# A change to a kernel

A Trainium2 kernel in raw Bass. Each change is traced through the code before it is run; then its result is given, and at the end why.

## The inputs

From the reference program:

~~~python
kernel_name = 'mk_xattn_ffn_d1_seqx_r8_2d0b1d'
~~~

The reference program's inputs, by name, type and shape:

~~~text
x: float32 [64, 64, 256]
ctx_2048: float32 [64, 64, 256]
_lenS2: int32 [64]
L0_xattn_w_q: float32 [256, 256]
L0_xattn_b_q: float32 [256]
L0_xattn_w_k: float32 [256, 256]
L0_xattn_b_k: float32 [256]
L0_xattn_w_v: float32 [256, 256]
L0_xattn_b_v: float32 [256]
L0_xattn_w_k_img: float32 [256, 256]
L0_xattn_b_k_img: float32 [256]
L0_xattn_w_v_img: float32 [256, 256]
L0_xattn_b_v_img: float32 [256]
L0_xattn_w_o: float32 [256, 256]
L0_xattn_b_o: float32 [256]
L0_xattn_g_q: float32 [256]
L0_xattn_g_k: float32 [256]
L0_xattn_g_k_img: float32 [256]
L0_ffn_gate_w: float32 [32, 256]
L0_ffn_Rg: float32 [128, 256]
L0_ffn_Ru: float32 [128, 256]
L0_ffn_Rd: float32 [128, 176]
L0_ffn_Ug: float32 [32, 128, 128]
L0_ffn_Cg: float32 [32, 176, 128]
L0_ffn_Uu: float32 [32, 128, 128]
L0_ffn_Cu: float32 [32, 176, 128]
L0_ffn_Ud: float32 [32, 128, 128]
L0_ffn_Cd: float32 [32, 256, 128]
L0_ffn_s_Rg: float32 [128, 256]
L0_ffn_s_Ug: float32 [128, 128]
L0_ffn_s_Cg: float32 [352, 128]
L0_ffn_s_Ru: float32 [128, 256]
L0_ffn_s_Uu: float32 [128, 128]
L0_ffn_s_Cu: float32 [352, 128]
L0_ffn_s_Rd: float32 [128, 352]
L0_ffn_s_Ud: float32 [128, 128]
L0_ffn_s_Cd: float32 [256, 128]
~~~

## The kernel

This version passes the check below. Parts that the changes do not touch are left out, as marked.

~~~python
from contextlib import ExitStack
import numpy as np
import concourse.bass as bass
from concourse import mybir
F32 = mybir.dt.float32
BF16 = mybir.dt.bfloat16
I32 = mybir.dt.int32
U32 = mybir.dt.uint32
ALU = mybir.AluOpType
ACT = mybir.ActivationFunctionType
AX = mybir.AxisListType
P = 128
BATCH, SEQ, DIM = 64, 64, 256
TOKENS = BATCH * SEQ
TILES = TOKENS // P
CH = DIM // P
HEADS, HD = 16, 16
PAIRS = HEADS // 2
GROUPS, GH = 2, 4
EXPERTS, TOPK = 32, 4
# ... lines 21 to 26 stand in the diff
SPAD = SCH * P
CAP = TOKENS + P
ETILES = (TOKENS * TOPK + EXPERTS * (P - 1)) // P + 1
DUMP = EXPERTS * CAP
FULL = TOKENS * TOPK // P
SPARE = ETILES - FULL
LN_EPS, RMS_EPS = 1e-5, 1e-6
ROW = DIM + 1
RAW = 2 * (RANK + INNER) + RANK + DIM
def live(i, n):
    return not isinstance(i, int) or 0 <= i < n
def past(i, k):
    return not isinstance(i, int) or i >= k
# ... lines 40 to 53 left out
def build(nc, a):
    ctx = ExitStack()
    with ctx:
        def sb(name, shape, dt=F32):
            return ctx.enter_context(nc.sbuf_tensor(name, shape, dt))
        def ps(name, shape):
            return ctx.enter_context(nc.psum_tensor(name, shape, F32))
# ... lines 61 to 68 left out
        ident = sb("ident", [P, P])
        tri = sb("tri", [P, P])
        ones = sb("ones", [P, P])
        tri_h = sb("tri_h", [P, P], BF16)
        ones_h = sb("ones_h", [P, P], BF16)
        headmask = sb("headmask", [P, GH])
        eiota = sb("eiota", [P, EXPERTS])
        ebase = sb("ebase", [P, EXPERTS])
        mhalf = sb("mhalf", [P, 2])
        wq = sb("wq", [P, CH, DIM])
        wkv = sb("wkv", [P, CH, 2 * DIM])
        wo = sb("wo", [P, CH, DIM])
        bq = sb("bq", [P, DIM])
        bk = sb("bk", [P, DIM])
        bo = sb("bo", [P, DIM])
        bv = sb("bv", [P, CH])
        gq = sb("gq", [P, CH])
# ... lines 86 to 92 stand in the diff
        down_w = sb("down_w", [P, EXPERTS, DIM])
        sup_w = sb("sup_w", [P, 2, SPAD])
        sdown_w = sb("sdown_w", [P, DIM])
# ... lines 96 to 108 stand in the diff
        def entries(engine, part, first, count, top, why):
            src = part[0:1, first:first + count] if isinstance(first, int) else part[0:1, bass.ds(first, count)]
            return nc.values_load_multi_w_load_instructions(
                src, engines=[engine], min_val=0, max_val=top, skip_runtime_bounds_check_because=why)[1]
        with ExitStack() as cx:
            def asb(name, shape, dt=F32):
                return cx.enter_context(nc.sbuf_tensor(name, shape, dt))
            def asem(name):
                return cx.enter_context(nc.semaphore(name))
            assert EXPERTS == TILES
            raw = asb("raw", [P, 2, RAW])
            o_ug, o_cg, o_uu, o_cu = 0, RANK, RANK + INNER, 2 * RANK + INNER
            o_ud, o_cd = 2 * (RANK + INNER), 2 * (RANK + INNER) + RANK
            sraw = asb("sraw", [P, 3 * RANK + 2 * SHARED + DIM])
            s_ug, s_cg, s_uu, s_cu = 0, RANK, RANK + SHARED, 2 * RANK + SHARED
            s_ud, s_cd = 2 * (RANK + SHARED), 2 * (RANK + SHARED) + RANK
# ... lines 125 to 172 left out
            s_ps = bank03[:, 0:GROUPS, :]
            kv_ps = bank03[:, 2, :]
            qkt_ps = bank03[:, 3, :].rearrange("p (c t) -> p c t", c=2 * CH)
            y_ps = bank4[:, DIM:2 * DIM]
            pt_ps = bank4[:, :].rearrange("p (c t) -> p c t", c=4)
            r_ps = bank5[:, 480:480 + EXPERTS]
            c_ps = bank5[:, 448:448 + EXPERTS]
            o_ps = bank5[:, 0:PAIRS * 2 * (HD + 1)].rearrange("p (g r d) -> p g r d", g=PAIRS, r=2)
            x2t_ps = bank6[:, 0:DIM]
            rgl_ps = bank6[:, 0:DIM + EXPERTS]
            xnt_ps = bank7[:, 0:DIM].rearrange("p (c t) -> p c t", c=CH)
            q_ps = bank7[:, 0:DIM]
            up_ps = bank7[:, 0:2 * INNER]
            down_ps = bank6[:, 0:DIM]
            ld_x, ld_ctx, ld_xres, v2_in, st_x1, st_x2t, sc_out = (
                [asem(f"{n}{k}") for k in range(2)]
                for n in ("ld_x", "ld_ctx", "ld_xres", "v2_in", "st_x1", "st_x2t", "sc_out"))
            ld_raw = [asem(f"ld_raw{k}") for k in range(2)]
            down_psum, down_kept, up_psum, up_kept = (asem(n) for n in ("down_psum", "down_kept", "up_psum", "up_kept"))
            st_fill = asem("st_fill")
            rows_done = asem("rows_done")
            ld_first, ld_next, ld_then, ld_shared = (
                asem(n) for n in ("ld_first", "ld_next", "ld_then", "ld_shared"))
# ... lines 196 to 201 stand in the diff
            xnt_psum, xnt_done, q_psum, kv_psum = (asem(n) for n in ("xnt_psum", "xnt_done", "q_psum", "kv_psum"))
            qb_done, kb_done, v_done, ssq_done, msq_done, rqk_done, kn_done = (
                asem(n) for n in ("qb_done", "kb_done", "v_done", "ssq_done", "msq_done", "rqk_done", "kn_done"))
            qkt_psum, ktm_done, s_psum, smax_done, ssub_done, prob_done = (
                asem(n) for n in ("qkt_psum", "ktm_done", "s_psum", "smax_done", "ssub_done", "prob_done"))
            pt_psum, pt0_done, pt1_done, o_psum, rsum_done, on_done, ot_psum, ot_done, y_psum, xrb_done, x1_done = (
                asem(n) for n in ("pt_psum", "pt0_done", "pt1_done", "o_psum", "rsum_done", "on_done", "ot_psum", "ot_done",
                                  "y_psum", "xrb_done", "x1_done"))
            ln2_st, ln2_mv, ln2_ve, ln2_rstd, xn2_done, x2t_psum, x2t_done = (
                asem(n) for n in ("ln2_st", "ln2_mv", "ln2_ve", "ln2_rstd", "xn2_done", "x2t_psum", "x2t_done"))
            rgu_psum, rgu_done, top_done, ntop_done, topi_done, topif_done, gexp_done, wden_done = (
                asem(n) for n in ("rgu_psum", "rgu_done", "top_done", "ntop_done", "topi_done",
                                  "topif_done", "gexp_done", "wden_done"))
            chosen_done, member_done, r_psum, rowof_done, picked_done, slotf_done, sloti_done, free_done = (
                asem(n) for n in ("chosen_done", "member_done", "r_psum", "rowof_done", "picked_done",
# ... lines 217 to 237 left out
            ld_no, found_done, found_psum = (asem(n) for n in ("ld_no", "found_done", "found_psum"))
            chain = asem("chain")
            def at_step(s, n):
                return isinstance(s, int) and s == n
            with nc.Block() as block:
                @block.sync
                def _(sp):
                    def constants(loads, done):
                        for tile, name in loads:
                            src = a[name].broadcast_to([P, DIM]) if name in ("bq", "bk", "bo") else a[name]
                            sp.dma_start(tile[:], src).then_inc(done, 16)
                    def body(s, ph):
                        i, b = s, ph % 2
                        if live(i, TILES):
                            if past(i, 2):
# ... lines 253 to 256 left out
                        if live(i, TILES):
                            if past(i, 2):
                                sp.wait_ge(kv_psum, i - 1)
                            src = ctx_t[i] if isinstance(i, int) else \
                                ctx_t[bass.ds(i, 1), :, :, :].rearrange("t p c k -> (t p) c k")
                            sp.dma_start(ctxt[:, b, :, :], src).then_inc(ld_ctx[b], 16)
# ... lines 263 to 265 left out
                        if live(i, TILES):
                            if past(i, 2):
# ... lines 268 to 274 left out
                        if live(i, TILES):
                            sp.wait_ge(v_done, i + 1)
                            if past(i, 2):
                                sp.wait_ge(o_psum, i - 1)
                            for n in range(2):
                                for r in range(2):
                                    sp.dma_start(v2[SEQ * r:SEQ * (r + 1), b, n, r, :, :],
                                                 v17[SEQ * n:SEQ * (n + 1), b, r, :, :]).then_inc(v2_in[b], 16)
                        i, b = s - 4, ph % 2
                        if live(i, TILES):
                            sp.wait_ge(x2t_done, i + 1)
                            sp.dma_start(at(xn2t_d, i), xn2t[:, b, :, :].rearrange("p c t -> p (c t)"))\
                                .then_inc(st_x2t[b], 16)
                        e, b = s, ph % 2
                        if live(e, EXPERTS):
                            if past(e, 2):
                                sp.wait_ge(up_psum, e - 1)
# ... lines 292 to 297 stand in the diff
                            sp.dma_start(srd_w[:, 0:2, :], a["srd"][0:2 * P].rearrange("(c p) r -> p c r", p=P))\
                                .then_inc(ld_shared, 16)
                            sp.dma_start(srd_w[0:SLAST, 2, :], a["srd"][2 * P:SHARED]).then_inc(ld_shared, 16)
                        if isinstance(s, int) and TILES <= s < TILES + 4:
                            n = SPARE * P // 4
                            k = s - TILES
                            sp.dma_start(xs_d[DUMP + k * n:DUMP + (k + 1) * n, :], a["spare"][k * n:(k + 1) * n])\
                                .then_inc(st_fill, 16)
# ... lines 306 to 311 stand in the diff
                        sp.wait_ge(st_x2t[k], 16 * TILES // 2)
                @block.tensor
                def _(pe):
                    def rank(s, ph):
                        i, b = s - 5, (ph - 5) % 2
                        if not live(i, TILES):
                            return
                        if live(s - 3, TILES):
                            pe.wait_ge(on_done, s - 2)
                        pe.wait_ge(member_done, i + 1)
                        nc.tensor.matmul(r_ps, tri_h[:, :], member[:, b, :], start=True, stop=True)
                        nc.tensor.matmul(c_ps, ones_h[:, :], member[:, b, :], start=True, stop=True).then_inc(r_psum, 1)
                    def p_turn(s, ph, r):
# ... lines 325 to 327 left out
                        if r == 0:
                            pe.wait_ge(prob_done, i + 1)
                            if past(i, 1):
# ... lines 331 to 333 left out
                        for k in range(4):
                            blk = 4 * r + k
                            m = nc.tensor.transpose(pt_ps[:, k, :], prob[:, b, blk, :], ident[:, :])
# ... lines 337 to 353 left out
                    def x_turn(s, ph):
# ... lines 355 to 360 left out
                        for c in range(CH):
                            m = nc.tensor.transpose(xnt_ps[:, c, :], xn1[:, b, c * P:(c + 1) * P], ident[:, :])
# ... lines 363 to 371 left out
                    def kv_in(s, ph):
# ... lines 373 to 377 left out
                        if past(i, 1):
# ... lines 379 to 384 left out
                    def qk_turn(s, ph):
# ... lines 386 to 390 left out
                        for c in range(CH):
                            nc.tensor.transpose(qkt_ps[:, c, :], qb[:, b, c * P:(c + 1) * P], ident[:, :])
                        for c in range(CH):
                            m = nc.tensor.transpose(qkt_ps[:, CH + c, :], kb[:, b, c * P:(c + 1) * P], ident[:, :])
                        m.then_inc(qkt_psum, 1)
                    def scores_ready(s, ph):
# ... lines 397 to 400 left out
                        if past(i, 1):
                            pe.wait_ge(ssub_done, i)
                    def scores(s, ph):
# ... lines 404 to 406 left out
                        for c in range(CH):
                            for n in range(2):
                                for g in range(GROUPS):
                                    feats = slice(64 * g, 64 * (g + 1))
# ... lines 411 to 414 left out
                    def x2_turn(s, ph):
# ... lines 416 to 419 left out
                        if past(i, 1):
# ... lines 421 to 423 left out
                        for c in range(CH):
                            m = nc.tensor.transpose(x2t_ps[:, c * P:(c + 1) * P], xn2[:, b, c * P:(c + 1) * P], ident[:, :])
# ... lines 426 to 434 left out
                    def o_turn(s, ph):
# ... lines 436 to 439 left out
                        for c in range(CH):
                            m = nc.tensor.transpose(pt_ps[:, c, :], on[:, b, c * P:(c + 1) * P], ident[:, :])
                        m.then_inc(ot_psum, 1)
                    def project(s, ph):
# ... lines 444 to 447 left out
                        for c in range(CH):
                            m = nc.tensor.matmul(y_ps, ot[:, b, c, :], wo[:, c, :], start=(c == 0), stop=(c == CH - 1))
                        m.then_inc(y_psum, 1)
                    def down_product(s, ph):
# ... lines 452 to 457 left out
                        nc.tensor.matmul(down_ps, raw[:, b, o_ud:o_ud + RANK], raw[:, b, o_cd:o_cd + DIM],
                                         start=True, stop=True).then_inc(down_psum, 1)
                    def up_products(s, ph):
# ... lines 461 to 465 left out
                        nc.tensor.matmul(up_ps[:, 0:INNER], raw[:, b, o_ug:o_ug + RANK],
                                         raw[:, b, o_cg:o_cg + INNER], start=True, stop=True)
                        nc.tensor.matmul(up_ps[:, INNER:2 * INNER], raw[:, b, o_uu:o_uu + RANK],
                                         raw[:, b, o_cu:o_cu + INNER], start=True, stop=True).then_inc(up_psum, 1)
                    def bias_product():
                        pe.wait_ge(set_up, 2 + CH)
                        pe.wait_ge(ld_then, 16 * len(loads_then))
                        for c in range(CH):
                            m = nc.tensor.matmul(bank4[:, 0:DIM], bv_cols[:, c, :], wo[:, c, :],
# ... lines 475 to 503 left out
                    for k in range(2):
                        m = nc.tensor.matmul(bank6[0:1, k * P:(k + 1) * P], found[:, k:k + 1],
                                             ident[:, :], start=True, stop=True)
                    m.then_inc(found_psum, 1)
                    pe.wait_ge(ld_shared, 4 * 16)
                    nc.tensor.matmul(bank03[:, 0, 0:SHARED], sraw[:, s_ug:s_ug + RANK], sraw[:, s_cg:s_cg + SHARED],
                                     start=True, stop=True)
                    nc.tensor.matmul(bank03[:, 1, 0:SHARED], sraw[:, s_uu:s_uu + RANK], sraw[:, s_cu:s_cu + SHARED],
                                     start=True, stop=True)
                    nc.tensor.matmul(bank03[:, 2, 0:DIM], sraw[:, s_ud:s_ud + RANK], sraw[:, s_cd:s_cd + DIM],
                                     start=True, stop=True).then_inc(sh_psum, 1)
                @block.scalar
                def _(act):
                    act.wait_ge(preset, 3)
                    def p_keep(s, ph, r, done):
# ... lines 519 to 522 left out
                        nc.scalar.activation(probt[:, b, 4 * r:4 * r + 4, :], pt_ps, ACT.Copy).then_inc(done, 1)
                    def body(s, ph):
# ... lines 525 to 527 left out
                        if live(i, TILES):
                            act.wait_ge(xnt_psum, i + 1)
                            nc.scalar.activation(xn1t[:, b, :, :], xnt_ps, ACT.Copy).then_inc(xnt_done, 1)
# ... lines 531 to 534 left out
                        if live(i, TILES):
                            act.wait_ge(qkt_psum, i + 1)
                            for c in range(CH):
                                nc.scalar.activation(qt[:, b, c, :], qkt_ps[:, c, :], ACT.Copy,
# ... lines 539 to 541 left out
                        if live(i, TILES):
                            kt = qkt_ps[:, CH:2 * CH, :].rearrange("p c (n k) -> p (c n) k", n=2)
                            for g in range(GH):
                                m = nc.scalar.activation(ktm[:, b, :, g, :], kt, ACT.Copy, scale=headmask[:, g:g + 1])
                            m.then_inc(ktm_done, 1)
                        p_keep(s, ph, 1, pt1_done)
                        if live(e, EXPERTS):
                            nc.scalar.activation(col(down_w, e), down_ps, ACT.Copy).then_inc(down_kept, 1)
                        i, b = s - 4, ph % 2
                        if live(i, TILES):
                            act.wait_ge(x2t_psum, i + 1)
                            if past(i, 2):
                                act.wait_ge(st_x2t[b], landed(i, 2, b) - 16)
                            nc.scalar.activation(xn2t[:, b, :, :].rearrange("p c t -> p (c t)"), x2t_ps,
                                                 ACT.Copy).then_inc(x2t_done, 1)
                        i, b = s - 1, (ph - 1) % 2
                        if live(i, TILES):
                            act.wait_ge(qb_done, i + 1)
                            if past(i, 1):
# ... lines 561 to 567 left out
                            if past(i, 2):
                                act.wait_ge(v2_in[b], landed(i, 2, b, 64) - 64)
                            nc.scalar.activation(
                                v17[:, b, :, :, 0:HD],
                                kv_ps[:, DIM:2 * DIM].rearrange("p (r g d) -> p r g d", r=2, g=PAIRS),
                                ACT.Copy).then_inc(v_done, 1)
                        i, b = s - 5, (ph - 5) % 2
                        if live(i, TILES):
# ... lines 576 to 581 left out
                            if past(i, 2):
                                act.wait_ge(sc_out[b], landed(i, 2, b, 64) - 64)
                            nc.scalar.activation(rgu[:, b, :, 0:DIM],
                                                 rgl[:, b, 0:DIM].unsqueeze(1).broadcast_to([P, TOPK, DIM]), ACT.Copy)
                            nc.scalar.activation(rgu[:, b, :, DIM:ROW].rearrange("p k o -> p (k o)"), col(names, i),
                                                 ACT.Copy).then_inc(rows_done, 1)
                        i, b = s - 3, (ph - 3) % 2
                        if live(i, TILES):
                            act.wait_ge(ot_psum, i + 1)
                            nc.scalar.activation(ot[:, b, :, :], pt_ps[:, 0:CH, :], ACT.Copy).then_inc(ot_done, 1)
# ... lines 592 to 595 left out
                        if live(i, TILES):
                            act.wait_ge(rgu_psum, i + 1)
                            if past(i, 2):
                                act.wait_ge(topi_done, i - 1)
                            nc.scalar.activation(rgl[:, b, :], rgl_ps, ACT.Copy).then_inc(rgu_done, 1)
                        if live(e, EXPERTS):
                            nc.scalar.activation(col(up_w, e), up_ps, ACT.Copy).then_inc(up_kept, 1)
# ... lines 603 to 609 left out
                def _(pool):
                    def scatter(s, ph, first, last):
# ... lines 612 to 614 left out
                        for k in range(first, last):
# ... lines 616 to 618 left out
                    def body(s, ph):
# ... lines 620 to 635 left out
                        if live(i, TILES):
                            if past(i, 2):
# ... lines 638 to 652 left out
                def _(dve):
# ... lines 654 to 664 left out
                    def slot_rows(s, ph):
# ... lines 666 to 669 left out
                        nc.vector.tensor_tensor(picked[:, b, :, :], chosen[:, b, :, :],
                                                rowof[:, b, :].unsqueeze(1).broadcast_to([P, TOPK, EXPERTS]),
                                                ALU.mult).then_inc(picked_done, 1)
# ... lines 673 to 675 left out
                        if past(i, 2):
# ... lines 677 to 695 left out
                    def norm1(s, ph):
                        i, b = s, ph % 2
                        if not live(i, TILES):
                            return
                        dve.wait_ge(ln1_rstd, i + 1)
                        nc.vector.tensor_scalar(xn1[:, b, :], xin[:, b, :], mean1[:, b, 0:1], rstd1[:, b, :],
                                                ALU.subtract, ALU.mult).then_inc(xn1_done, 1)
# ... lines 703 to 734 left out
                    def o_norm(s, ph):
# ... lines 736 to 742 left out
                        nc.vector.tensor_tensor(
                            ov, o_ps[:, :, :, 0:HD].rearrange("p g r d -> p (g r) d"),
                            rsum[:, b, :, :].rearrange("p g r -> p (g r)").unsqueeze(2).broadcast_to([P, HEADS, HD]),
                            ALU.mult).then_inc(on_done, 1)
                    def mean_square(s, ph):
# ... lines 748 to 751 left out
                        nc.vector.tensor_scalar(ssq[:, b, :], ssq[:, b, :], 1.0 / DIM, RMS_EPS, ALU.mult, ALU.add)\
                            .then_inc(msq_done, 1)
                    def k_norm(s, ph):
# ... lines 755 to 758 left out
                        nc.vector.tensor_scalar(kb[:, b, :], kb[:, b, :], rqk[:, b, 1:2], None, ALU.mult)\
                            .then_inc(kn_done, 1)
                    def gate_top(s, ph):
# ... lines 762 to 769 left out
                        nc.vector.tensor_scalar(ntop[:, b, :], top8[:, b, 0:1], -1.0, None, ALU.mult).then_inc(ntop_done, 1)
# ... lines 771 to 795 left out
                    def gate_weights(s, ph):
# ... lines 797 to 800 left out
                        nc.vector.scalar_tensor_tensor(out=wden[:, b, 0:1], in0=zsum[:, b, 0:1], scalar=1e-20,
                                                       in1=zsum[:, b, 1:2], op0=ALU.mult, op1=ALU.add)\
# ... lines 803 to 806 left out
                        nc.vector.tensor_scalar(col(weights, i), etop[:, b, :], wden[:, b, 1:2], None, ALU.mult)
                    def residual(s, ph):
# ... lines 809 to 813 left out
                        if past(i, 2):
                            dve.wait_ge(st_x1[b], landed(i, 2, b) - 16)
                        nc.vector.tensor_tensor(x1[:, b, :], y_ps, xrb[:, b, :], ALU.add).then_inc(x1_done, 1)
                        dve.wait_ge(x1_done, i + 1)
                        nc.vector.bn_stats(stats2[:, b, :], x1[:, b, :]).then_inc(ln2_st, 1)
                    def norm2(s, ph):
# ... lines 820 to 823 left out
                        nc.vector.tensor_scalar(xn2[:, b, :], x1[:, b, :], mean2[:, b, 0:1], rstd2[:, b, :],
                                                ALU.subtract, ALU.mult).then_inc(xn2_done, 1)
                    def set_up_biases():
                        dve.wait_ge(ld_next, 16 * len(loads_next))
                        nc.vector.tensor_tensor(gqk[:, :], gq[:, :], gk[:, :], ALU.mult).then_inc(set_up, 1)
                        dve.wait_ge(set_up, 1)
                        nc.vector.tensor_scalar(gqk[:, :], gqk[:, :], float(HD) ** -0.5, None, ALU.mult)\
                            .then_inc(set_up, 1)
                        for c in range(CH):
                            nc.vector.tensor_scalar(bv_cols[:, c, :], ones[:, :], bv[:, c:c + 1], None, ALU.mult)\
                                .then_inc(set_up, 1)
                    def body(s, ph):
                        if at_step(s, 1):
                            dve.wait_ge(ld_first, 16 * len(loads_first))
                        if at_step(s, 2):
                            set_up_biases()
                        if at_step(s, 3):
                            dve.wait_ge(ld_then, 16 * len(loads_then))
                            nc.vector.tensor_copy(tri_h[:, :], tri[:, :]).then_inc(halves_done, 1)
                            nc.vector.tensor_copy(ones_h[:, :], ones[:, :]).then_inc(halves_done, 1)
                            nc.vector.tensor_copy(free[:, :], ebase[:, :]).then_inc(free_done, 1)
                            dve.wait_ge(bias_psum, 1)
                            nc.vector.tensor_tensor(bo[:, :], bank4[:, 0:DIM], bo[:, :], ALU.add).then_inc(bo_done, 1)
# ... lines 847 to 857 stand in the diff
                            rank_keep(s, ph)
                        residual(s, ph)
                        choose(s, ph)
                        gate_weights(s, ph)
                        norm2(s, ph)
                        slot_rows(s, ph)
                    run(dve, body)
                    done = [0]
                    def step(ins):
                        ins.then_inc(chain, 1)
                        done[0] += 1
                        dve.wait_ge(chain, done[0])
# ... lines 870 to 872 left out
                    step(nc.vector.tensor_tensor(total_f[:, :], free[:, :], ebase[:, :], ALU.subtract))
# ... lines 874 to 876 left out
                    step(nc.vector.tensor_tensor_scan(ends[:, :], ones[:, 0:EXPERTS], tiles_f[:, :], 0.0,
                                                      ALU.mult, ALU.add))
                    step(nc.vector.tensor_tensor(over[:, :], ends[:, :], tile_no[:, 0:1].broadcast_to([P, EXPERTS]),
                                                 ALU.is_le))
                    step(nc.vector.tensor_tensor(skipped[:, :], over[:, :], tiles_f[:, :], ALU.mult))
# ... lines 882 to 884 left out
                    step(nc.vector.tensor_scalar(start[:, :], start[:, :], float(P), None, ALU.mult))
                    nc.vector.tensor_scalar(found[:, 0:1], owner[:, :], float(EXPERTS - 1), None, ALU.min)
                    step(nc.vector.scalar_tensor_tensor(out=row[:, :], in0=owner[:, :], scalar=float(CAP),
                                                        in1=start[:, :], op0=ALU.mult, op1=ALU.add))
# ... lines 889 to 891 left out
                    nc.vector.tensor_copy(table[:, 0, LOOK + FULL:LOOK + ETILES], eiota[0:1, :])
                    nc.vector.scalar_tensor_tensor(out=table[:, 1, LOOK + FULL:LOOK + ETILES], in0=tiles_f[0:1, :],
                                                   scalar=float(P), in1=ebase[0:1, :], op0=ALU.mult, op1=ALU.add)
                    dve.wait_ge(found_psum, 1)
                    step(nc.vector.tensor_copy(
                        table[:, :, LOOK:LOOK + FULL],
                        bank6[0:1, 0:2 * P].rearrange("p (c t) -> p c t", c=2)))
                    nc.vector.memset(sup_w[:, :, SHARED:SPAD], 0.0)
                    dve.wait_ge(sh_psum, 1)
                    nc.vector.tensor_copy(sup_w[:, 0, 0:SHARED], bank03[:, 0, 0:SHARED])
                    nc.vector.tensor_copy(sup_w[:, 1, 0:SHARED], bank03[:, 1, 0:SHARED])
                    step(nc.vector.tensor_copy(sdown_w[:, :], bank03[:, 2, 0:DIM]))
        with ExitStack() as cx:
            def esb(name, shape, dt=F32):
                return cx.enter_context(nc.sbuf_tensor(name, shape, dt))
            def esem(name):
                return cx.enter_context(nc.semaphore(name))
            RING, AHEAD = 4, 8
# ... lines 910 to 927 stand in the diff
             yo_done, name_done, fenced) = (esem(n) for n in (
# ... lines 929 to 935 stand in the diff
                if not isinstance(s, int) or s >= EXPERTS // 2:
                    return
                if s % GROUP == 0:
                    free_row[engine] = entries(engine, counts, first + s, GROUP, DUMP - P,
                                               "a region's base and at most TOKENS tokens")
                dst = xs_d[bass.ds(free_row[engine][s % GROUP], P), :].rearrange("(a b) d -> a (b d)", a=16)
                eng.dma_start(dst, a["tails"][first + s]).then_inc(tail_out[engine], 16)
            def run_experts(eng, body):
                pipeline(eng, 2 * AHEAD, N, N + LAG, AHEAD, body)
            DEPTH = 4
            x2t = esb("x2t", [P, DEPTH, CH, P])
            xr1 = esb("xr1", [P, DEPTH, DIM])
            rt = esb("rt", [P, 2, 2, P])
            sg = esb("sg", [P, 2, SCH, P])
            sh = esb("sh", [P, 2, SCH, P])
            srt = esb("srt", [P, 2, P])
            wts = esb("wts", [P, DEPTH, TOPK])
            got = esb("got", [P, DEPTH, TOPK, DIM])
            scaled = esb("scaled", [P, 2, 2, DIM])
            part = esb("part", [P, 2, 2, DIM])
            acc = esb("acc", [P, 2, 3, DIM])
            rt_ps = bank03[:, 0, 0:2 * P]
            g_ps = bank03[:, 1, 0:SPAD]
            u_ps = bank03[:, 2, 0:SPAD]
            srt_ps = bank03[:, 3, 0:P]
            sy_ps = [bank7[:, 0:DIM], bank6[:, 0:DIM]]
# ... lines 962 to 971 left out
            with nc.Block() as block:
                @block.sync
                def _(sp):
                    first = [None]
                    def expert(s, ph):
                        fill_tail(sp, mybir.EngineType.SP, s, 0)
                        i, b = s, ph % AHEAD
                        if live(i, N):
                            if b % RING == 0:
                                first[0] = entries(mybir.EngineType.SP, table[:, 1, :], i + LOOK, RING,
                                                   DUMP + (SPARE - 1) * P,
                                                   "clamped when the table was made")
                            if past(i, AHEAD):
                                sp.wait_ge(name_done, i - AHEAD + 1)
                            sp.dma_start(xg[:, b, :], xs_d[bass.ds(first[0][b % RING], P), :]).then_inc(ld_xg[b], 16)
# ... lines 987 to 989 left out
                    with sp.Fori(0, (N - FULL) // AHEAD) as g:
                        for u in range(AHEAD):
                            expert(g * AHEAD + (FULL + u), u)
                    def combine(s, ph):
                        i, b = s, ph % DEPTH
                        if live(i, TILES):
                            if past(i, DEPTH):
# ... lines 997 to 1000 left out
                        if live(i, TILES):
                            if past(i, DEPTH):
                                sp.wait_ge(sum_done, 3 * (i - DEPTH + 1))
                            sp.dma_start(xr1[:, b, :], at(x1_d, i)).then_inc(ld_x1[b], 16)
                            if isinstance(i, int) and i == 0:
                                for k in range(RING):
                                    sp.wait_ge(st_y[k], 16 * N // RING)
# ... lines 1008 to 1016 left out
                @block.tensor
                def _(pe):
                    owners = [None]
                    def expert(s, ph):
                        if ph % AHEAD == 0:
                            owners[0] = entries(mybir.EngineType.PE, table[:, 0, :], s - DOWN + LOOK,
                                                DOWN - UP + AHEAD, EXPERTS - 1,
                                                "clamped to the last expert when the table was made")
                        def weight(w, lag):
                            e = owners[0][DOWN - lag + ph % AHEAD]
                            return w[:, bass.ds(e, 1), :].rearrange("p e n -> p (e n)")
                        i, b = s - DOWN, (ph - DOWN) % 2
                        if live(i, N):
# ... lines 1030 to 1053 stand in the diff
                            pe.wait_ge(xgt_done, i + 1)
                            nc.tensor.matmul(gu_ps[b][:, 0:INNER], xgt[:, b, 0, :], w[:, 0:INNER],
                                             start=True, stop=True)
                            nc.tensor.matmul(gu_ps[b][:, INNER:2 * INNER], xgt[:, b, 1, :], w[:, INNER:2 * INNER],
                                             start=True, stop=True).then_inc(gu_psum, 1)
                        i = s - TURN
                        if live(i, N):
                            b = (ph - TURN) % AHEAD
                            pe.wait_ge(ld_xg[b], landed(i, AHEAD, b))
                            if past(i, 1):
                                pe.wait_ge(xgt_done, i)
                            for c in range(2):
                                m = nc.tensor.transpose(xgt_ps[:, c * P:(c + 1) * P],
                                                        xg[:, b, c * P:(c + 1) * P], ident[:, :])
                            m.then_inc(xgt_psum, 1)
                    run_experts(pe, expert)
                    def combine(s, ph):
                        i, b = s - 4, ph % 2
                        if live(i, TILES):
                            if past(i, 2):
# ... lines 1074 to 1093 left out
                                m = nc.tensor.matmul(u_ps[:, c * P:(c + 1) * P], sup_w[:, 1, c * P:(c + 1) * P],
                                                     rt[:, b, 1, :], start=True, stop=True)
                            m.then_inc(u_psum, 1)
                        i, b = s - 1, (ph - 1) % 2
                        if live(i, TILES):
                            d = (ph - 1) % DEPTH
                            pe.wait_ge(ld_x2t[d], landed(i, DEPTH, d))
                            for r in range(2):
                                for c in range(CH):
                                    m = nc.tensor.matmul(rt_ps[:, r * P:(r + 1) * P], srgu_w[:, c, r, :],
                                                         x2t[:, d, c, :], start=(c == 0), stop=(c == CH - 1))
                            m.then_inc(rt_psum, 1)
                    run_combine(pe, combine)
# ... lines 1107 to 1116 stand in the diff
                            nc.scalar.activation(gated[:, b, :], gu_ps[b][:, 0:INNER], ACT.Silu).then_inc(gated_done, 1)
                        i, b = s - TURN, (ph - TURN) % 2
                        if live(i, N):
                            act.wait_ge(xgt_psum, i + 1)
                            nc.scalar.activation(xgt[:, b, :, :].rearrange("p c t -> p (c t)"), xgt_ps, ACT.Copy)\
                                .then_inc(xgt_done, 1)
                    run_experts(act, expert)
                    def combine(s, ph):
                        i, b = s - 3, (ph - 3) % 2
                        if live(i, TILES):
                            act.wait_ge(srt_psum, i + 1)
                            nc.scalar.activation(srt[:, b, :], srt_ps, ACT.Copy).then_inc(srt_done, 1)
# ... lines 1129 to 1134 left out
                        if live(i, TILES):
                            act.wait_ge(rt_psum, i + 1)
                            nc.scalar.activation(rt[:, b, :, :].rearrange("p c t -> p (c t)"), rt_ps, ACT.Copy)\
# ... lines 1138 to 1140 left out
                def _(pool):
                    def expert(s, ph):
                        fill_tail(pool, mybir.EngineType.Pool, s, EXPERTS // 2)
                        i, b = s - LAG, (ph - LAG) % RING
                        if live(i, N):
                            if past(i, RING):
                                pool.wait_ge(fenced, i - RING + 1)
                            pool.wait_ge(yo_done, 2 * i + 2)
                            nc.gpsimd.tensor_tensor(fence[:, b:b + 1], ones[:, 0:1], ones[:, 0:1], ALU.mult)\
# ... lines 1150 to 1154 left out
                    def combine(s, ph):
                        i, b, d = s - 4, ph % 2, ph % DEPTH
                        if live(i, TILES):
                            pool.wait_ge(wts_done, i + 1)
                            pool.wait_ge(ld_got[d], landed(i, DEPTH, d))
                            nc.gpsimd.tensor_tensor(scaled[:, b, :, :], got[:, d, 0:2, :],
                                                    wts[:, d, 0:2].unsqueeze(2).broadcast_to([P, 2, DIM]), ALU.mult)\
                                .then_inc(scaled_done, 1)
                            if past(i, 2):
# ... lines 1164 to 1168 left out
                            pool.wait_ge(part_done, 2 * i + 1)
                            nc.gpsimd.tensor_tensor(part[:, b, 1, :], part[:, b, 0, :], xr1[:, d, :], ALU.add)\
                                .then_inc(part_done, 1)
                    run_combine(pool, combine)
                @block.vector
                def _(dve):
                    def expert(s, ph):
                        i, b = s - DOWN, (ph - DOWN) % 2
                        if live(i, N):
                            o = (ph - DOWN) % RING
                            dve.wait_ge(ye_psum, i + 1)
                            if past(i, RING):
                                dve.wait_ge(st_y[o], landed(i, RING, o) - 16)
# ... lines 1182 to 1196 stand in the diff
                            dve.wait_ge(xgt_psum, i + 1)
                            if past(i, AHEAD):
                                dve.wait_ge(yo_done, 2 * (i - AHEAD + 1))
                            nc.vector.tensor_copy(name_f[:, b, :], xg[:, b, DIM:ROW]).then_inc(name_done, 1)
                    run_experts(dve, expert)
                    def combine(s, ph):
                        i, b = s - 2, ph % 2
                        if live(i, TILES):
                            dve.wait_ge(sg_done, i + 1)
                            dve.wait_ge(u_psum, i + 1)
                            nc.vector.tensor_tensor(sh[:, b, :, :].rearrange("p c t -> p (c t)"), u_ps,
                                                    sg[:, b, :, :].rearrange("p c t -> p (c t)"), ALU.mult)\
                                .then_inc(sh_done2, 1)
                        i, b, d = s - 4, ph % 2, ph % DEPTH
                        if live(i, TILES):
                            if past(i, 2):
# ... lines 1213 to 1218 left out
                            for k in range(2):
                                dve.wait_ge(sum_done, 3 * i + k + 1)
                                nc.vector.scalar_tensor_tensor(
                                    out=acc[:, b, k + 1, :], in0=got[:, d, 2 + k, :], scalar=wts[:, d, 2 + k:3 + k],
                                    in1=acc[:, b, k, :], op0=ALU.mult, op1=ALU.add).then_inc(sum_done, 1)
                        i, b = s - 1, (ph - 1) % DEPTH
                        if live(i, TILES):
                            nc.vector.tensor_scalar(wts[:, b, :], col(weights, i), 1.0, None, ALU.mult)\
                                .then_inc(wts_done, 1)
                    run_combine(dve, combine)
def kernel(**inputs):
# ... lines 1230 to 1232 left out
    def rows(w):
# ... lines 1234 to 1236 left out
    def filler(first, tiles):
        f = np.zeros((tiles, P, ROW), np.float32)
        f[:, :, DIM] = TOKENS * TOPK + first * P + np.arange(tiles * P).reshape(tiles, P)
# ... lines 1240 to 1245 left out
    arrays = {
        "x": x,
        "ctxt": ctx.T.reshape(CH, P, TOKENS).transpose(1, 0, 2),
        "ident": np.eye(P, dtype=np.float32),
# ... lines 1250 to 1253 left out
        "ebase": np.tile(np.arange(EXPERTS, dtype=np.float32) * CAP, (P, 1)),
# ... lines 1255 to 1258 left out
        "wq": rows(get["xattn_w_q"]),
        "wkv": np.concatenate([rows(get["xattn_w_k_img"]), rows(wv)], axis=2),
        "wo": rows(get["xattn_w_o"]),
# ... lines 1262 to 1264 left out
        "rgu": np.concatenate([rows(get["ffn_Rg"]), rows(get["ffn_Ru"]), rows(get["ffn_gate_w"])], axis=2),
        "rd": get["ffn_Rd"].T.reshape(2, HALF, RANK).transpose(1, 0, 2),
        "srgu": np.stack([rows(get["ffn_s_Rg"]), rows(get["ffn_s_Ru"])], axis=2),
# ... lines 1268 to 1281 left out
~~~

## The check

Each version is built for the chip and then run in the instruction-level simulator with its race detector on. The run must end, and the outputs must be finite and agree with the reference within bounds. A version can fail by a data race, a semaphore race, a deadlock, NaN or inf, wrong values, a read of memory that it has not written, or a refusal by the build. The simulator fills memory that was never written with NaN and refuses most reads of bytes that still belong to an earlier tile.

## Change 1, to the kernel above

~~~diff
--- before.py
+++ after.py
@@ -21,6 +21,8 @@
 RANK = 128
 INNER = 176
 HALF = INNER // 2
+REST = 64
+MOST = INNER - REST
 SHARED = 2 * INNER
 SCH = 3
 SLAST = SHARED - 2 * P
@@ -86,7 +88,8 @@
         gk = sb("gk", [P, CH])
         gqk = sb("gqk", [P, CH])
         rgu_w = sb("rgu_w", [P, CH, DIM + EXPERTS])
-        rd_w = sb("rd_w", [HALF, 2, RANK])
+        rd_a = sb("rd_a", [MOST, 2, RANK])
+        rd_b = sb("rd_b", [P, RANK])
         srgu_w = sb("srgu_w", [P, CH, 2, RANK])
         srd_w = sb("srd_w", [P, SCH, RANK])
         up_w = sb("up_w", [P, EXPERTS, 2 * INNER])
@@ -96,13 +99,15 @@
         names = sb("names", [P, TILES, TOPK])
         weights = sb("weights", [P, TILES, TOPK])
         bank03 = ps("bank03", [P, 4, 512])
-        bank4, bank5, bank6, bank7 = (ps(f"bank{k}", [P, 512]) for k in range(4, 8))
+        bank4, bank5 = (ps(f"bank{k}", [P, 512]) for k in range(4, 6))
+        bank67 = ps("bank67", [P, 2, 512])
+        bank6, bank7 = bank67[:, 0, :], bank67[:, 1, :]
         loads_first = [(ident, "ident"), (wq, "wq"), (bq, "bq")]
         loads_next = [(wkv, "wkv"), (bk, "bk"), (gq, "gq"), (gk, "gk"), (headmask, "headmask"), (ones, "ones"),
                       (bv, "bv")]
         loads_then = [(wo, "wo"), (bo, "bo"), (rgu_w, "rgu"), (eiota, "eiota"), (tri, "tri"),
-                      (ebase, "ebase"), (names, "names"), (rd_w, "rd")]
-        LOOK = 11
+                      (ebase, "ebase"), (names, "names")]
+        LOOK = 12
         GROUP = 4
         table = sb("table", [1, 2, ETILES + 2 * LOOK + 2], I32)
         counts = sb("counts", [1, EXPERTS], I32)
@@ -196,6 +201,7 @@
             set_up = asem("set_up")
             bias_psum, bo_done = asem("bias_psum"), asem("bo_done")
             halves_done = asem("halves_done")
+            ld_rd = asem("ld_rd")
             sh_psum = asem("sh_psum")
             preset = asem("preset")
             ln1_st, ln1_mv, ln1_ve, ln1_rstd, xn1_done = (asem(n) for n in ("ln1_st", "ln1_mv", "ln1_ve", "ln1_rstd", "xn1_done"))
@@ -292,6 +298,12 @@
                             sp.dma_start(raw[:, b, :], at(a["raw"], e)).then_inc(ld_raw[b], 16)
                         if at_step(s, 0):
                             constants(loads_then, ld_then)
+                            low, high = a["rd"][:, 0, :], a["rd"][:, 1, :]
+                            for rows, src in ((rd_a[0:HALF, 0, :], low), (rd_a[HALF:MOST, 0, :], high[0:MOST - HALF]),
+                                              (rd_a[0:HALF - REST, 1, :], low[REST:HALF]),
+                                              (rd_a[HALF - REST:MOST, 1, :], high), (rd_b[0:REST, :], high[HALF - REST:HALF]),
+                                              (rd_b[REST:P, :], low[0:REST])):
+                                sp.dma_start(rows, src).then_inc(ld_rd, 16)
                         if at_step(s, TILES):
                             sp.dma_start(sraw[:, :], a["sraw"]).then_inc(ld_shared, 16)
                             sp.dma_start(srgu_w[:], a["srgu"]).then_inc(ld_shared, 16)
@@ -306,6 +318,7 @@
                     sp.dma_start(tile_no[:, :], a["tileno"]).then_inc(ld_no, 16)
                     run(sp, body)
                     sp.wait_ge(st_fill, 16 * 4)
+                    sp.wait_ge(ld_rd, 16 * 6)
                     sp.wait_ge(ld_shared, 4 * 16)
                     for k in range(2):
                         sp.wait_ge(st_x1[k], 16 * TILES // 2)
@@ -847,11 +860,11 @@
                         norm1_stats(s, ph)
                         norm1_mean(s, ph)
                         k_bias(s, ph)
+                        norm1(s, ph)
                         soft_max(s, ph)
                         mean_square(s, ph)
                         o_norm(s, ph)
                         soft(s, ph)
-                        norm1(s, ph)
                         k_norm(s, ph)
                         gate_top(s, ph)
                         if not live(s - 4, TILES):
@@ -910,18 +923,18 @@
             xg = esb("xg", [P, AHEAD, ROW])
             xgt = esb("xgt", [P, 2, 2, P])
             gated = esb("gated", [P, 2, INNER])
-            h = esb("h", [P, 2, INNER])
-            ht = esb("ht", [HALF, 2, 2, P])
-            rdt = esb("rdt", [P, 2, P])
+            h = esb("h", [P, 2, 2 * INNER])
+            ht = esb("ht", [P, 2, 3, P])
+            rdt = esb("rdt", [P, 2, 2, P])
             yo = esb("yo", [P, RING, DIM])
             name_f = esb("name_f", [P, AHEAD, 1])
             name_i = esb("name_i", [P, RING, 1], I32)
             fence = esb("fence", [P, RING])
             xgt_ps = bank03[:, 0, 0:2 * P]
-            ht_ps = [bank03[0:HALF, 1, 0:2 * P], bank7[0:HALF, 0:2 * P]]
+            ht_ps = bank03[:, 1, 0:3 * P].rearrange("p (c m) -> p c m", c=3)
             gu_ps = [bank03[:, 2 + k, 0:2 * INNER] for k in range(2)]
             y_ps = [bank4[:, 0:DIM], bank5[:, 0:DIM]]
-            rd_ps = bank6[:, 0:P]
+            rd_ps = bank67[:, :, 0:P]
             ld_xg = [esem(f"ld_xg{k}") for k in range(AHEAD)]
             st_y = [esem(f"st_y{k}") for k in range(RING)]
             (xgt_psum, xgt_done, gu_psum, gated_done, h_done, ht_psum, ht_done, rd_psum, rdt_done, ye_psum,
@@ -929,7 +942,7 @@
                  "xgt_psum", "xgt_done", "gu_psum", "gated_done", "h_done", "ht_psum", "ht_done", "rd_psum",
                  "rdt_done", "ye_psum", "yo_done", "name_done", "fenced"))
             N = ETILES
-            TURN, UP, HTURN, RDOWN, DOWN, LAG = 3, 5, 7, 9, 11, 12
+            TURN, UP, HTURN, RDOWN, DOWN, LAG = 3, 5, 8, 10, 12, 13
             tail_out = {mybir.EngineType.SP: esem("tail_out0"), mybir.EngineType.Pool: esem("tail_out1")}
             free_row = {}
             def fill_tail(eng, engine, s, first):
@@ -1030,24 +1043,29 @@
                             pe.wait_ge(rdt_done, i + 1)
                             if past(i, 2):
                                 pe.wait_ge(yo_done, 2 * (i - 1))
-                            nc.tensor.matmul(y_ps[b], rdt[:, b, :], weight(down_w, DOWN), start=True, stop=True)\
+                            nc.tensor.matmul(y_ps[b], rdt[:, (ph - DOWN) // 2 % 2, b, :], weight(down_w, DOWN), start=True, stop=True)\
                                 .then_inc(ye_psum, 1)
-                        i, b = s - RDOWN, (ph - RDOWN) % 2
-                        if live(i, N):
-                            pe.wait_ge(ht_done, i + 1)
-                            if past(i, 1):
+                        i, b = s - RDOWN, (ph - RDOWN) // 2 % 2
+                        if (ph - RDOWN) % 2 == 0 and live(i, N):
+                            pe.wait_ge(ht_done, i + 2)
+                            if past(i, 2):
                                 pe.wait_ge(rdt_done, i)
-                            for c in range(2):
-                                m = nc.tensor.matmul(rd_ps, rd_w[:, c, :], ht[:, b, c, :],
-                                                     start=(c == 0), stop=(c == 1))
-                            m.then_inc(rd_psum, 1)
-                        i, b = s - HTURN, (ph - HTURN) % 2
-                        if live(i, N):
-                            pe.wait_ge(h_done, i + 1)
-                            for c in range(2):
-                                m = nc.tensor.transpose(ht_ps[b][:, c * P:(c + 1) * P],
-                                                        h[:, b, c * HALF:(c + 1) * HALF], ident[:, :])
-                            m.then_inc(ht_psum, 1)
+                            for t in range(2):
+                                nc.tensor.matmul(rd_ps[:, t, :], rd_a[:, t, :], ht[0:MOST, b, t, :], start=True, stop=False)
+                            for t in range(2):
+                                rows = slice(REST * t, REST * (t + 1))
+                                m = nc.tensor.matmul(rd_ps[:, t, :], rd_b[rows, :], ht[rows, b, 2, :],
+                                                     start=False, stop=True)
+                            m.then_inc(rd_psum, 2)
+                        i, b = s - HTURN, (ph - HTURN) // 2 % 2
+                        if (ph - HTURN) % 2 == 0 and live(i, N):
+                            pe.wait_ge(h_done, i + 2)
+                            if past(i, 2):
+                                pe.wait_ge(ht_done, i)
+                            for t in range(2):
+                                first = (INNER + REST) * t
+                                nc.tensor.transpose(ht_ps[0:MOST, t, :], h[:, b, first:first + MOST], ident[:, :])
+                            nc.tensor.transpose(ht_ps[:, 2, :], h[:, b, MOST:INNER + REST], ident[:, :])                                .then_inc(ht_psum, 2)
                         i, b = s - UP, (ph - UP) % 2
                         if live(i, N):
                             w = weight(up_w, UP)
@@ -1107,10 +1125,10 @@
                 @block.scalar
                 def _(act):
                     def expert(s, ph):
-                        i, b = s - RDOWN, (ph - RDOWN) % 2
-                        if live(i, N):
-                            act.wait_ge(rd_psum, i + 1)
-                            nc.scalar.activation(rdt[:, b, :], rd_ps, ACT.Copy).then_inc(rdt_done, 1)
+                        i, b = s - RDOWN, (ph - RDOWN) // 2 % 2
+                        if (ph - RDOWN) % 2 == 0 and live(i, N):
+                            act.wait_ge(rd_psum, i + 2)
+                            nc.scalar.activation(rdt[:, b, :, :], rd_ps, ACT.Copy).then_inc(rdt_done, 2)
                         i, b = s - UP, (ph - UP) % 2
                         if live(i, N):
                             act.wait_ge(gu_psum, i + 1)
@@ -1182,15 +1200,15 @@
                             nc.vector.tensor_copy(yo[:, o, :], y_ps[b]).then_inc(yo_done, 1)
                             nc.vector.tensor_copy(name_i[:, o, :], name_f[:, (ph - DOWN) % AHEAD, :])\
                                 .then_inc(yo_done, 1)
-                        i, b = s - HTURN, (ph - HTURN) % 2
-                        if live(i, N):
-                            dve.wait_ge(ht_psum, i + 1)
-                            nc.vector.tensor_copy(ht[:, b, :, :].rearrange("p c t -> p (c t)"), ht_ps[b])\
-                                .then_inc(ht_done, 1)
+                        i, b = s - HTURN, (ph - HTURN) // 2 % 2
+                        if (ph - HTURN) % 2 == 0 and live(i, N):
+                            dve.wait_ge(ht_psum, i + 2)
+                            nc.vector.tensor_copy(ht[:, b, :, :], ht_ps).then_inc(ht_done, 2)
                         i, b = s - UP, (ph - UP) % 2
                         if live(i, N):
                             dve.wait_ge(gated_done, i + 1)
-                            nc.vector.tensor_tensor(h[:, b, :], gu_ps[b][:, INNER:2 * INNER], gated[:, b, :], ALU.mult)\
+                            k = INNER * ((ph - UP) % 2)
+                            nc.vector.tensor_tensor(h[:, (ph - UP) // 2 % 2, k:k + INNER], gu_ps[b][:, INNER:2 * INNER], gated[:, b, :], ALU.mult)\
                                 .then_inc(h_done, 1)
                         i, b = s - 4, (ph - 4) % AHEAD
                         if live(i, N):
~~~

### Trace

**Step 1. The diff, in order.**
- Constants: REST=64, MOST=112.
- `rd_w` becomes `rd_a` [112,2,128] and `rd_b` [128,128].
- Banks 6 and 7 become one PSUM tensor `bank67`, with `bank6` and `bank7` as views.
- `rd` leaves `loads_then`; LOOK goes from 11 to 12.
- New semaphore `ld_rd`, six DMAs on SP, and a wait for 96.
- DVE: `norm1` moves ahead of `soft_max`.
- `h`, `ht` and `rdt` now hold pairs of items, two pair slots each. `ht_ps` becomes one buffer in bank 1; `rd_ps` spans banks 6 and 7.
- HTURN, RDOWN, DOWN, LAG become 8, 10, 12, 13.
- PE, ACT and DVE do the transpose, its copy, the Rd product and its copy only at even phases, with increments of 2. DVE writes `h` at offset 0 or 176.

**Step 2. Do the six loads place the Rd rows correctly?** `low` holds rows 0..87 and `high` rows 88..175. `rd_a[:,0]` gets 0..87 and 88..111. `rd_a[:,1]` gets 64..87 (24 rows) and 88..175. `rd_b[0:64]` gets `high[24:88]`, rows 112..175, and `rd_b[64:128]` gets rows 0..63. For t=1 the transpose starts at column 240, feature 64 of the odd item. The middle transpose takes columns 112..239, which are features 112..175 of the even item and 0..63 of the odd one. Both sides agree. `sp.wait_ge(ld_rd, 16 * 6)` covers all six loads before the first block ends.

**Step 3. Are the PSUM operands legal?** `ht_ps` is 384 fp32, 1536 bytes, inside bank 1. The DVE copy reads 128 partitions, while t=0,1 write only 112. Is that a read of unwritten bytes? The product into `bank03[:, 1, 0:SHARED]` wrote all 128 partitions of columns 0..351 earlier, in the same tensor. The stale rows land in `ht[112:128]`, and the products read `ht[0:MOST, ...]` for those columns. `rd_ps[:, t, :]` puts each accumulation group in its own bank, so neither start clears the other's bits. The two K=64 row tiles (partitions 0 and 64) also write different banks, which is what the Trainium skill's PSUM page asks of different row tiles.

**Step 4. Lookahead.** N=(16384+4064)//128+1=160, which is even, so pairs are complete. PE loads 15 entries from s-12+12=s; at s=168 it ends at 183, and the table has 160+24+2=186. UP at ph=7 takes index 7+7=14, the last of the 15. The end at N+LAG=173 reaches item 159 at LAG. The initialisation of the padding is in left-out lines. SBUF growth is about 4 KiB in the second phase and half a KiB in the first; the full total cannot be formed.

**Step 5. `norm1` moved.** It overwrites `xn1[:, b]`, last read by the PE transposes of item s-2. `k_bias` still stands before it and should take item s-1's `kv_psum`; its lines are left out, as is the producer of `ln1_rstd`. Nothing printed shows a cycle or a lost edge here.

**Step 6. Pair counts.** At s=10, PE waits `ht_done` >= 2; DVE gave 2 at step 8. At s=12, pair 2 waits `rdt_done` >= 2, which ACT gave for pair 0. `down` of item 0 at s=12 waits `rdt_done` >= 1 and reads slot 0. A middle case: pair 20 at s=28 transposes after `h_done` >= 22 and `ht_done` >= 20. The last pair, 158, transposes at s=166, with h of 159 made at step 164. Is `ht` reuse safe? Pair i overwrites pair i-4, whose product PE issued at step i+6, before the transposes at i+8 that DVE waits for. `rdt` closes the same way. The Trainium skill states that matmuls complete in program order.

**Step 7. `h` reuse.** DVE writes item i at step i+5 after `gated_done` >= i+1, which follows ACT's wait on `gu_psum` >= i+1, which follows PE's UP of item i. For even i, PE read pair i-4 at step i+4, earlier in its order. Closed.

**Step 8. What protected `gu_ps`?** The UP block of PE has only `pe.wait_ge(xgt_done, i + 1)` before it writes `gu_ps[b]`, with b = i%2. That buffer was read by DVE in `h` of item i-2, so PE needs `h_done` >= i-1 = s-6. The removed block ran every step and waited `h_done` >= (s-7)+1 = s-6, exactly that edge, just before UP. The new block waits `h_done` >= (s-8)+2 = s-6, but only at even s.
At even s the edge stands. At odd s the newest such wait is from s-1 and is worth s-7, one short.

**Step 9. First odd trip, s=7.** UP has i=2, b=0. DOWN, RDOWN and HTURN are all not live, and at s=6 they were not live either. So PE has never waited on `h_done`. It waits `xgt_done` >= 3, then writes `gu_ps[0]`, bank 2. DVE's `h` of item 0 reads `gu_ps[0][:, INNER:2*INNER]` after `gated_done` >= 1. Does `xgt_done` >= 3 imply that read? ACT gives it at its step 5, after the Silu of item 0, so ACT's own read is ordered. ACT waits on nothing from DVE there. DVE's read is left unordered against the matmul.

**Step 10. Could another wait close it in the steady state?** Take s=25: UP item 20 overwrites what DVE reads for h of item 18, at DVE step 23.
- `yo_done` >= 2*(13-1)=24 covers item 11, copied at DVE step 23, but that copy stands before the `h` instruction of the step.
- `ht_done` at s=24 reaches pair 14, DVE step 22.
- `rdt_done` comes from ACT.
- `ld_xg` goes back through `name_done` to a DVE step about eight earlier.

None covers h of item 18. The edge is missing at every odd step.

**Step 11. The same loss on `gated`.** ACT writes `gated[:, b, :]` after `gu_psum` >= i+1 only. Its order against DVE's read of item i-2 ran through PE's lost wait. For i=2, ACT may overwrite `gated[:, 0, :]` while DVE reads item 0.

**Step 12. Weighing.** The arithmetic, placement and pair counts hold, and no deadlock appears in the printed lines. The fault is that PE's write to `gu_ps` at odd steps is unordered with DVE's read in the same bank. `gated` has the same gap. The missing order exists on every schedule, so the race detector should report it, first around s=7, before any value is compared. The forecast is a data race.

Verdict before the run: it fails with a data race (chance of passing: 4 in 100).

### Result

The version failed with a data race.

~~~text
PsumBankConflict: PSUM bank conflict (core 0): PE WRITE(bank03) and the earlier DVE READ(bank03) both use PSUM bank 2, partitions 0-31, and nothing orders them: the earlier instruction is DVE instruction #1028 and engine PE is only synchronized with DVE instructions through #1026.
Prior Instruction I-5683 : DVE TensorTensor wait:S[gated_done]>=1 out=[dt.float32@h_set:[[704, 128], [1, 176]]] in=[dt.float32@bank03_set+1200:[[2048, 128], [1, 176]], dt.float32@gated_set:[[352, 128], [1, 176]]] op=AluOpType.mult  update:S[h_done]++1
Current Instruction I-3528 :  PE Matmult out=[dt.float32@bank03_set+1024:[[2048, 128], [1, 176]]] in=[dt.float32@up_w_set:R[PE_tmp_3526][[11264, 128], [1, 176]], dt.float32@xgt_set:[[512, 128], [1, 128]]] start_tensor_calc=True stop_tensor_calc=True tile_size=(128, 128) tile_position=(0, 0) 
~~~

## Trying a fix

Steps 8 and 9 found this fault: I-5683, DVE #1028, is item 0's read of `gu_ps[0]`, in bank 2; I-3528 is item 2's UP matmul. PE's order reaches only #1026. A wait in UP restores the edge, and step 11's `gated` edge with it.

~~~diff
--- before.py
+++ after.py
@@ -1070,4 +1070,6 @@
                         if live(i, N):
                             w = weight(up_w, UP)
+                            if past(i, 2):
+                                pe.wait_ge(h_done, i - 1)
                             pe.wait_ge(xgt_done, i + 1)
                             nc.tensor.matmul(gu_ps[b][:, 0:INNER], xgt[:, b, 0, :], w[:, 0:INNER],
~~~

Item i's UP now waits until DVE has read item i-2 from the same buffer, and `gu_psum` carries that order to ACT's write of `gated`. DVE makes that read at step i+3 while PE waits at i+5, so no cycle is expected. The count is one per item. The pair slots and the bank 6 and 7 handover recount cleanly; what remains is a fault in left-out lines or in values that the race hid. Chance of passing: 88 in 100.

The patched version passed the check.

The pass confirms that ordering UP's matmuls after DVE's product for item i-2 cures the fault; it was run in the simulator, not on a chip. The wait adds nothing at even steps, where HTURN already asks for s-6. At odd steps it takes away PE's freedom to run ahead of that read, which the kernel before the change did not have either. No printed line needs another repair.

## Why change 1 failed

The deciding rule is the check's: two engines that use one PSUM bank and the same partitions need an order between them. The Trainium skill's PSUM page agrees: a TensorE write beside a VectorE read in one bank and quadrant raises `PSUM_COLLISION`, and the read can return wrong data. A chip is exposed too whenever the accesses overlap (not run). Before the change UP had no `h_done` wait either; HTURN=7 ran every step just before it.

The trace in hindsight. Steps 8 and 9 decided it. Step 10 recounts correctly: at s=25, `yo_done` >= 24 reaches item 11, and `h_done` >= 18 from s=24 falls short of the 19 needed. The gap on `gated` in step 11 is closed in the patched version by the same wait, since it precedes the `gu_psum` increment that ACT awaits. Step 5 rested on the left-out `k_bias` lines and step 4 left the padding's initialisation open. The patched version keeps both and passes the simulator.

To carry over. When a block is moved to a later step or made to run every second step, list each wait in it and recompute, for every step of the new pattern (here odd and even), what it guaranteed to the later blocks on the same engine that overwrite a shared buffer, and through their semaphores to other engines.
